# A change to a kernel

A Trainium2 kernel in raw Bass. Each change is traced through the code before it is run; then its result is given, and at the end why.

## The inputs

From the reference program:

~~~python
kernel_name = 'mk_seq_postln_d1_jaxref_r4_95c1f3'
~~~

The reference program's inputs, by name, type and shape:

~~~text
L0_attn_x: float32 [8, 1024, 256]
L0_attn_w_q: float32 [256, 256]
L0_attn_s_q: float32 []
L0_attn_b_q: float32 [256]
L0_attn_w_k: float32 [256, 256]
L0_attn_s_k: float32 []
L0_attn_b_k: float32 [256]
L0_attn_w_v: float32 [256, 256]
L0_attn_s_v: float32 []
L0_attn_b_v: float32 [256]
L0_attn_w_o: float32 [256, 256]
L0_attn_s_o: float32 []
L0_attn_b_o: float32 [256]
L0_ffn_w_gate: float32 [704, 256]
L0_ffn_w_up: float32 [704, 256]
L0_ffn_w_down: float32 [256, 704]
~~~

## The kernel

This version passes the check below. Parts that the changes do not touch are left out, as marked.

~~~python
import itertools
import math
from contextlib import ExitStack
from dataclasses import dataclass
from typing import Callable
import concourse.bass as bass
from concourse import mybir
F32 = mybir.dt.float32
F32R = mybir.dt.float32r
BF16 = mybir.dt.bfloat16
ALU = mybir.AluOpType
ACT = mybir.ActivationFunctionType
AX = mybir.AxisListType
P = 128
BANK = 512
NB, S, H = 8, 1024, 256
T = NB * S
# ... lines 18 to 20 left out
HC = H // P
GH = 4
NG = NH // GH
AV = 32
GP = GH // 2
# ... lines 26 to 29 left out
DV = D + 1
# ... lines 31 to 35 left out
RING = 3
PR = 3
PAIRS = 3
LOADS = 16 * 4 * SLOTS
NGR = NB * NG
QH = S // BANK
# ... lines 42 to 64 left out
class At:
# ... lines 66 to 69 left out
    def lin(self, a, c=0):
        return a * self.k + c if self.r is None else self.r * (a * self.u) + (a * self.k + c)
# ... lines 72 to 77 left out
    def ok(self, n):
        return self.r is not None or 0 <= self.k < n
def steps(eng, first, lo, hi, last, unroll):
# ... lines 81 to 86 left out
    for k in range(hi, last):
# ... lines 88 to 106 left out
def max_column(u):
    half, pair, t = max_tile_at(u)
    return (half * GP + pair) * (S // P) + t
# ... lines 110 to 126 left out
                                                                             q=BQ)
            for b in range(P // BQ):
                sp.dma_start(rows[:, :, b, :], self.mrow[b * BQ:(b + 1) * BQ, part].bitcast(F32)
                             ).then_inc(self.arrived, 16)
def build(nc, x, w_q, s_q, b_q, w_k, s_k, b_k, w_v, s_v, b_v, w_o, s_o, b_o, w_gate, w_up, w_down, out):
    x_tok = x.rearrange("b s h -> (b s) h")
    out_tok = out.rearrange("b s h -> (b s) h")
    qk_dram = nc.dram_tensor("qk_parts", [2, 2, NB, H, S], F32, kind="Internal").ap()
    ctx_dram = nc.dram_tensor("ctx_raw", [NG, P, T], F32, kind="Internal").ap()
    rden_dram = nc.dram_tensor("rden", [NH, T], F32, kind="Internal").ap()
    with ExitStack() as ctx:
        sb = lambda name, shape, dt=F32: ctx.enter_context(nc.sbuf_tensor(name, shape, dt))
        sem = lambda name: ctx.enter_context(nc.semaphore(name))
        local = lambda inner: lambda name, shape, dt=F32: inner.enter_context(nc.sbuf_tensor(name, shape, dt))
        ps = ctx.enter_context(nc.psum_tensor("ps", [P, 8, BANK], F32))
        ident = sb("ident", [P, P])
        wT = sb("wT", [P, 2, HC, H])
        s_all = sb("s_all", [P, 4])
        b_col = sb("b_col", [P, 2, HC])
        b_row = sb("b_row", [P, 2, H])
        amax_w = sb("amax_w", [P, 3, 8 * H // BLK])
        rcp_w = sb("rcp_w", [P, 3, 8 * H // BLK])
        numbers = sb("numbers", [P, 4])
        qs = sb("qs", [P, RING, GP, S], F32R)
        ks = sb("ks", [P, RING, GP, S], F32R)
        stack_in = [sem(f"stack_in{j}") for j in range(RING)]
        negmax = sb("negmax", [P, RING, MU])
        turned_rows = sb("turned_rows", [P, MU])
        mrow = sb("mrow", [P, 2, MU], F32R)
        craw = sb("craw", [P, QH, BANK])
        sums = sb("sums", [GH * SB, QH, BANK // SB])
        maxima_out = MaximaOut(turned_rows, mrow, sem("mrow_turned"), sem("mrow_parted"), sem("mrow_in"))
        qk_stored = [sem(f"qk_stored{j}") for j in range(2)]
        craw_ready = sem("craw_ready")
        craw_stored = [sem(f"craw_stored{j}") for j in range(QH)]
        rden_ready = sem("rden_ready")
        rden_stored = sem("rden_stored")
        c_in = [sem(f"c_in{j}") for j in range(PAIRS)]
        x_in = [sem(f"x3_in{j}") for j in range(PAIRS)]
        weights_in = [sem(f"weights_in{j}") for j in range(4)]
        qk_consts_in = [sem(f"qk_consts_in{j}") for j in range(2)]
        vo_consts_in = sem("vo_consts_in")
        ffn_w_in = [sem(f"ffn_w_in{j}") for j in range(3)]
        qk_float = sem("qk_float")
        v_ready = sem("v_ready")
        wt_psum = sem("wt_psum")
        wt_ready = sem("wt_ready")
        wt_split = sem("wt_split")
        scales_done = sem("scales_done")
        with ExitStack() as inner:
            sbi = local(inner)
            vals = sbi("vals", [P, NTILES, NH, DV])
            first = project(nc, sbi, sem, x_tok, (w_q, w_k, w_v, w_o), (s_q, s_k, s_v, s_o), (b_q, b_k, b_v, b_o),
                            (w_gate, w_up, w_down), amax_w, rcp_w, scales_done, qk_dram, vals, ps, ident, wT, s_all, b_col, b_row, numbers, weights_in, qk_consts_in,
                            vo_consts_in, qs, ks, stack_in, negmax, maxima_out, qk_stored, qk_float,
                            v_ready)
        cin = sb("cin", [P, PAIRS, 2, HC, 2 * P])
        xin = sb("xin3", [P, PAIRS, 2, H])
        wguT = sb("wguT", [P, 2, HC, 2 * I], F32R)
        wdT = sb("wdT", [P, (I + P - 1) // P, H])
        buffers = feed_buffers(sb)
# ... lines 188 to 193 stand in the diff
        with ExitStack() as inner:
            second = attend(nc, local(inner), sem, room, qk_dram, vals, ctx_dram, rden_dram, ps, ident,
# ... lines 196 to 202 stand in the diff
                first.sync(sp)
                second.sync(sp)
                third.sync(sp, range(TILES_RUN))
            @block.gpsimd
            def _(pool):
                first.gpsimd(pool)
                second.gpsimd(pool)
                third.gpsimd(pool, range(TILES_RUN))
            @block.tensor
            def _(pe):
                first.tensor(pe)
                second.tensor(pe)
                third.tensor(pe, range(FILL, TILES_RUN))
            @block.scalar
            def _(act):
                first.scalar(act)
                second.scalar(act)
                third.scalar(act, range(FILL, TILES_RUN))
            @block.vector
            def _(dve):
                first.vector(dve)
                second.vector(dve)
                third.vector(dve, range(FILL, TILES_RUN))
def project(nc, sb, sem, x_tok, ws, ss, bs, ffn_ws, amax_w, rcp_w, scales_done, qk_dram, vals, ps, ident, wT, s_all, b_col, b_row, numbers, weights_in,
            qk_consts_in, vo_consts_in, qs, ks, stack_in, negmax, maxima_out, qk_stored, qk_float, v_ready):
    C = BANK
    NCH = T // C
    TJ = C // P
    MAX_FROM = S // C + 3
    MAX_PER = 4
    TURN = MAX_FROM + MU // MAX_PER
    LAST = NTILES - S // P
    MX, QK, VV = 2, 4, 6
    w_nat = (vals[:, LAST:].rearrange("p t h d -> p (t h d)")[:, 0:4 * HC * H]
             .rearrange("p (m c h) -> p m c h", m=4, c=HC))
    xh = qs[:, 2].rearrange("p j n -> p (j n)").rearrange("p (s c n) -> p s c n", s=2, c=HC)
    wqk = sb("wqk", [P, 2, 2, HC, H], F32R)
    xin = sb("xin", [P, 2, TJ, H])
    xT = sb("xT", [P, 2, HC, C])
    xl = sb("xl", [P, 2, HC, C], F32R)
    qf = sb("qf", [P, 2, C])
    parts = sb("parts", [P, 2, 4, 2, C], F32R)
    stage = sb("stage", [P, 8 * H])
    stage_in = sem("stage_in")
    halfmax = sb("halfmax", [P, 2, 2, MU])
    ident_zero = sem("ident_zero")
    ident_ready = sem("ident_ready")
    numbers_ready = sem("numbers_ready")
    v_ones = sem("v_ones")
    wT_psum = sem("wT_psum")
    wT_ready = sem("wT_ready")
    w_split = sem("w_split")
    x_in = [sem(f"x_in{j}") for j in range(2)]
    xT_psum = sem("xT_psum")
    xT_ready = sem("xT_ready")
    xh_ready = sem("xh_ready")
    x_split = sem("x_split")
    qk_psum = sem("qk_psum")
    qk_split = sem("qk_split")
    ones_ready = sem("ones_ready")
    v_psum = sem("v_psum")
# ... lines 264 to 287 left out
    def sync(sp):
# ... lines 289 to 296 left out
        def first_groups(i):
            for group, first in ((0, S // C), (1, TURN - 4)):
# ... lines 299 to 302 left out
                if first <= i.k < first + len(PARTS_Q):
                    for side, stack in enumerate((qs, ks)):
# ... lines 305 to 313 left out
        for i in chunks():
# ... lines 315 to 318 left out
            for m in range(4):
                sp.wait_ge(qk_split, i.lin(4, m + 1))
                half = qk_dram[m // 2].rearrange("t b (c p) n -> b c p t n", p=P)
                half = half[bass.ds(i.turn(2, 1), 1), m % 2, :, :, i.slot(2) * C:(i.slot(2) + 1) * C]
                sp.dma_start(half.rearrange("b p t n -> (b p) t n"),
                             parts[:, i.slot(2), m].bitcast(F32)).then_inc(qk_stored[i.slot(2)], 16)
    def gpsimd(pool):
        nc.gpsimd.memset(ident[:, :], 0.0).then_inc(ident_zero, 1)
        pool.wait_ge(ident_zero, 1)
        nc.gpsimd.affine_select(out=ident[:, :], in_=ident[:, :], compare_op=ALU.not_equal, fill=1.0, base=0,
# ... lines 329 to 338 left out
        for n, value in enumerate((EPS, -0.5, 1e-12, FLAT)):
            nc.gpsimd.memset(numbers[:, n:n + 1], value).then_inc(numbers_ready, 1)
        pool.wait_ge(v_ones, 1)
        pool.wait_ge(numbers_ready, 4)
        for half in range(2):
            top = half * HALF
            nc.gpsimd.memset(ks[top + P // 4:top + HALF, :, :, :].bitcast(F32), 1.0).then_inc(ones_ready, 1)
# ... lines 346 to 349 left out
    def tensor(pe):
        def weights_by_input(m):
# ... lines 352 to 354 left out
            for c in range(HC):
                for o in range(HC):
                    last = nc.tensor.transpose(ps[:, w_bank(m), c * H + o * P:c * H + (o + 1) * P],
                                               w_nat[:, m, o, c * P:(c + 1) * P], ident[:, :])
            last.then_inc(wT_psum, 1)
        def transpose_x(i):
            pe.wait_ge(x_in[i.slot(2)], i.turn(2, 16, 16))
            wait(pe, xT_ready, i.lin(1))
            for c in range(HC):
                for j in range(TJ):
                    last = nc.tensor.transpose(ps[:, c, j * P:(j + 1) * P],
                                               xin[:, i.slot(2), j, c * P:(c + 1) * P], ident[:, :])
            last.then_inc(xT_psum, 1)
        def max_unit(i, k):
# ... lines 369 to 375 left out
            for half in range(2):
                rows = slice(half * HALF, half * HALF + KR)
                last = nc.tensor.matmul(ps[:, MX + half, :], qs[rows, group, pair, t * P:(t + 1) * P],
                                        ks[rows, group, pair, bank * BANK:(bank + 1) * BANK],
                                        start=True, stop=True)
            last.then_inc(max_psum, 1)
        def queries_and_keys(i, m):
            wait(pe, qk_float, i.lin(4, m - 1))
            for n, (a, b) in enumerate(PROJECTED):
# ... lines 385 to 387 left out
                for c in range(HC):
                    last = nc.tensor.matmul(ps[:, QK + m % 2, :], wqk[:, a, m // 2, c, (m % 2) * P:(m % 2 + 1) * P],
                                            x_half[:, i.slot(2), c, :], start=n == 0 and c == 0,
                                            stop=n == len(PROJECTED) - 1 and c == HC - 1)
            last.then_inc(qk_psum, 1)
        def values(i, j):
            if j % 2 == 0:
                wait(pe, v_ready, i.lin(2, j // 2 - 1))
            for c in range(HC):
                last = nc.tensor.matmul(ps[:, VV + j // 2, (j % 2) * H:(j % 2 + 1) * H],
                                        xT[:, i.slot(2), c, j * P:(j + 1) * P], wT[:, 0, c, :],
                                        start=c == 0, stop=c == HC - 1)
            if j % 2 == 1:
                last.then_inc(v_psum, 1)
# ... lines 402 to 406 left out
        for i in chunks():
# ... lines 408 to 416 left out
            if i.k == 0:
# ... lines 418 to 421 left out
                values(i, 0)
            else:
                values(i, 0)
                queries_and_keys(i, 1)
            max_unit(i, 1)
            values(i, 1)
            queries_and_keys(i, 2)
            max_unit(i, 2)
            if i.k < NCH - 1:
                values(i, 2)
            queries_and_keys(i, 3)
            max_unit(i, 3)
            if i.k == NCH - 1:
                values(i, 2)
            values(i, 3)
        pe.wait_ge(max_read, MU + LEAD)
        pe.wait_ge(v_ones, 2)
    def scalar(act):
        def copy_xT(i):
            act.wait_ge(xT_psum, i.lin(1, 1))
            if i.plus(2).ok(NCH):
# ... lines 443 to 479 left out
    def vector(dve):
# ... lines 481 to 519 left out
        def values(i, n):
            dve.wait_ge(v_psum, i.lin(2, n + 1))
            for j in (2 * n, 2 * n + 1):
                last = nc.vector.scalar_tensor_tensor(
                    out=vals[:, i.k * TJ + j, :, 0:D],
                    in0=ps[:, VV + n, (j % 2) * H:(j % 2 + 1) * H].rearrange("p (h d) -> p h d", d=D),
                    scalar=s_all[:, 2:3], in1=b_row[:, 0].rearrange("p (h d) -> p h d", d=D),
                    op0=ALU.mult, op1=ALU.add)
            last.then_inc(v_ready, 1)
# ... lines 529 to 531 left out
        for i in chunks():
# ... lines 533 to 536 left out
            if 0 < i.k < NCH - 1:
                split_x(i.plus(1))
            split_qk(i, 0)
            take_max(i, 1)
            split_qk(i, 1)
            if i.k == 0:
                split_x(i.plus(1))
                dve.wait_ge(vo_consts_in, 64)
                dve.wait_ge(wT_psum, 3)
            if i.k == NTILES // TJ - S // C:
                dve.wait_ge(wT_psum, 4)
            values(i, 0)
            take_max(i, 2)
            split_qk(i, 2)
            take_max(i, 3)
            if i.k == TURN - 1:
                whole_max(0, S // P, MU)
            split_qk(i, 3)
            values(i, 1)
            weight_scales(scale_job(i.plus(-1)))
        whole_max(1, LEAD // GH, MU + LEAD)
    return Programs(sync, gpsimd, tensor, scalar, vector)
def ffn_weight_jobs(wgu, wd):
    np_ = wgu.shape[0]
    return [(wgu[:, 0].rearrange("p j (n e) -> p (j n) e", e=BLK), np_, 8 * H // BLK),
            (wgu[:, 1].rearrange("p j (n e) -> p (j n) e", e=BLK), np_, 8 * H // BLK),
            (wd[:, :, :].rearrange("p c (n e) -> p (c n) e", e=BLK), P, HC * I // BLK)]
def invert_sums(nc, dve, i, sums, craw_stored, rden_ready):
    for qh in range(QH):
        dve.wait_ge(craw_stored[qh], i.lin(32, 32))
    nc.vector.reciprocal(sums[:, :, :], sums[:, :, :]).then_inc(rden_ready, 1)
def store_rden(sp, i, rden_dram, sums, rden_ready, rden_stored):
    sp.wait_ge(rden_ready, i.lin(1, 1))
    n = i.lin(1)
    for qh in range(QH):
        dst = rden_dram[bass.ds((n % NG) * GH, GH), bass.ds((n // NG) * S + qh * BANK, BANK)]
        sp.dma_start(dst.rearrange("h (s n) -> h s n", s=SB), sums[:, qh]).then_inc(rden_stored, 16)
def load_context(sp, i, ctx_dram, rden_dram, cin, c_in):
    n = (i.k // 2) % PAIRS
    raw = ctx_dram.rearrange("(c g) (h a) t -> c (g h) a t", c=HC, a=AV)[:, :, 0:D, :]
    rden = rden_dram.rearrange("(c h) t -> c h t", c=HC)
    for c in range(HC):
        sp.dma_start(cin[:, n, 0, c], raw[c, :, :, bass.ds(i.lin(P), 2 * P)]).then_inc(c_in[n], 16)
        sp.dma_start(cin[:, n, 1, c], rden[c, :, bass.ds(i.lin(P), 2 * P)].unsqueeze(1)
                     .to_broadcast([NH // HC, D, 2 * P])).then_inc(c_in[n], 16)
def load_x(sp, i, x_tok, xin, x_in):
    n = (i.k // 2) % PAIRS
    sp.dma_start(xin[:, n], x_tok[bass.ds(i.lin(P), 2 * P), :].rearrange("(j p) h -> p j h", p=P)
                 ).then_inc(x_in[n], 16)
def load_stack(eng, i, side, j, qk_dram, stack, stack_in):
    n = i.slot(RING)
    groups = qk_dram[side].rearrange("t b (g j a d) n -> t (b g) a d j n", d=D, a=2, j=GP)
    part = (PARTS_Q, PARTS_K)[side][j]
    for half in range(2):
        src = groups[part, bass.ds(i.lin(1), 1), half].rearrange("x d j n -> (x d) j n")
        at = half * HALF + j * D
        eng.dma_start(stack[at:at + D, n].bitcast(F32), src).then_inc(stack_in[n], 16)
def load_stacks(eng, i, qk_dram, qs, ks, stack_in):
    for side, stack in enumerate((qs, ks)):
        for j in range(len(PARTS_Q)):
            load_stack(eng, i, side, j, qk_dram, stack, stack_in)
# ... lines 598 to 604 stand in the diff
    MX, SC, PV = 0, 4, 7
    WB = I // 8
    FQ_PER_GROUP = 8
    FQ_STEPS = 6 * (2 * len(MIDS) + 5)
    prob = room[:, :].rearrange("p (r h n) -> p r h n", r=PR, h=GH)
    wgu = sb("wgu", [WB, 2, 8, H])
    max_psum = sem("max_psum")
    max_read = sem("max_read")
    score_psum = sem("score_psum")
    prob_ready = sem("prob_ready")
    pv_done = sem("pv_done")
    fq_chain = sem("fq_chain")
    def projections_done(eng):
        for j in range(2):
            eng.wait_ge(qk_stored[j], 64 * (T // BANK // 2))
        eng.wait_ge(v_ready, 2 * (T // BANK))
    BARE = (NGR - 1) * ST - AHEAD
# ... lines 622 to 629 stand in the diff
    def paired(i, s):
        return number(i, s) > BARE
    def score_order(i, s):
        return ALONE_ORDER if paired(i, s) else SCORE_ORDER
    def score_bank(i, s, n):
        if paired(i, s):
            return BARE_BANKS[((number(i, s) - BARE - 1) * GH + n) % len(BARE_BANKS)]
        return SC + (number(i, s) * GH + n) % SRING
    def prob_slot(i, s):
        return (i.k * ST + s) % PR
    def scores_due(i, s, n):
        return s * GH + n - (len(BARE_BANKS) if paired(i, s) else SRING) + 1
    def items():
        for g in range(1, NGR):
            for u in range(LEAD if g == 1 else 0, MU):
                yield g, u
    item = {which: n for n, which in enumerate(items())}
    def groups():
        return (At(None, k, RING) for k in range(-1, NGR))
    def maxima(i, s):
        if s < ST - AHEAD:
            return i.plus(1), 2 * (s + AHEAD)
        return i.plus(2), 2 * (s - (ST - AHEAD))
    def sync(sp):
        projections_done(sp)
        def store(i, qh):
            sp.wait_ge(craw_ready, i.lin(QH, qh + 1))
            n = i.lin(1)
            sp.dma_start(ctx_dram[bass.ds(n % NG, 1), :, bass.ds((n // NG) * S + qh * BANK, BANK)]
                         .rearrange("a p n -> (a p) n"), craw[:, qh]).then_inc(craw_stored[qh], 16)
            if qh == 0:
                wait(sp, rden_stored, i.lin(16 * QH))
            sp.dma_start(sums[:, qh], craw[D:P:AV, qh, :].rearrange("h (s n) -> h s n", s=SB)
                         ).then_inc(craw_stored[qh], 16)
        for i in groups():
            if i.ok(NGR - 2):
                wait(sp, pv_done, i.lin(ST))
                load_stacks(sp, i.plus(2), qk_dram, qs, ks, stack_in)
            if i.k == 0:
                for j in range(2):
                    sp.dma_start(wgu[:, j], ffn_ws[j].rearrange("(j p) h -> p j h", p=WB)).then_inc(ffn_w_in[j], 16)
                sp.dma_start(wd[:, :, :], ffn_ws[2].rearrange("(c p) i -> p c i", p=P)).then_inc(ffn_w_in[2], 16)
            if i.plus(-1).ok(NGR):
                store_rden(sp, i.plus(-1), rden_dram, sums, rden_ready, rden_stored)
            if i.ok(NGR):
                store(i, 0)
            if i.ok(NGR - 1):
                maxima_out.into_stack(sp, qs, i.plus(1))
            if i.k == NGR - 3:
                for qh in range(QH):
# ... lines 680 to 686 stand in the diff
                store(i, 1)
    def tensor(pe):
        def max_due(i, u):
            if u == 0:
                pe.wait_ge(stack_in[i.slot(RING)], i.turn(RING, LOADS, LOADS))
            wait(pe, max_read, item[i.k, u] - 1)
        def max_bank(i, u, bank):
            half, pair, t = max_tile_at(u)
            rows = slice(half * HALF, half * HALF + KR)
            return nc.tensor.matmul(ps[:, MX + 2 * (item[i.k, u] % 2) + bank, :],
                                    qs[rows, i.slot(RING), pair, t * P:(t + 1) * P],
                                    ks[rows, i.slot(RING), pair, bank * BANK:(bank + 1) * BANK],
                                    start=True, stop=True)
        def score_tile(i, s, n):
            slot = i.slot(RING)
            if s == 0 and n == 0:
                pe.wait_ge(maxima_out.arrived, i.lin(ARRIVED, ARRIVED))
            wait(pe, prob_ready, i.lin(ST * GH, scores_due(i, s, n)))
            if number(i, s) == BARE + 1 and n == 0:
                pe.wait_ge(max_read, len(item))
            if i.k == 0 and s * GH + n < SRING:
                pe.wait_ge(qk_float, 4 * (T // BANK) - 1 + n % 2)
                pe.wait_ge(v_ready, 2 * (T // BANK) - 1)
            qh, kt = divmod(s, KT)
            pair, half = divmod(score_order(i, s)[n], 2)
            rows = slice(half * HALF, half * HALF + KM)
            nc.tensor.matmul(ps[:, score_bank(i, s, n), :],
                             ks[rows, slot, pair, kt * P:(kt + 1) * P],
                             qs[rows, slot, pair, qh * BANK:(qh + 1) * BANK],
                             start=True, stop=True).then_inc(score_psum, 1)
        def max_and_scores(j, u, ahead, first):
            if j is not None:
                max_due(j, u)
            for bank in range(QH):
                if j is not None:
                    last = max_bank(j, u, bank)
                    if bank == QH - 1:
                        last.then_inc(max_psum, 1)
                if ahead is not None:
                    score_tile(*ahead, first + bank)
        def values(i, s, half):
            qh, kt = divmod(s, KT)
            cols = slice(half * BANK // 2, (half + 1) * BANK // 2)
            if half == 0:
                pe.wait_ge(prob_ready, i.lin(ST * GH, (s + 1) * GH))
                if kt == 0:
                    wait(pe, craw_ready, i.lin(QH, qh))
                if i.k == 0 and s == 0:
                    pe.wait_ge(v_ready, 2 * (T // BANK))
            for h in range(GH):
                last = nc.tensor.matmul(ps[h * AV:h * AV + DV, PV, cols],
                                        vals[:, i.k // NG * KT + kt, i.k % NG * GH + h, :],
                                        prob[:, prob_slot(i, s), h, cols], start=kt == 0 and half == 0,
                                        stop=kt == KT - 1 and half == 1)
            if half == 1:
                last.then_inc(pv_done, 1)
        def weights_across(n):
            u, piece = divmod(n, PIECES)
            if not 0 <= u < 2 * HC:
                return
            m, c = divmod(u, HC)
            if n == 0:
                pe.wait_ge(fq_chain, FQ_STEPS)
            if piece == 0:
                wait(pe, wt_split, u)
            for j in (2 * piece, 2 * piece + 1):
                last = nc.tensor.transpose(ps[:, WT + j // 4, (j % 4) * WB:(j % 4 + 1) * WB],
# ... lines 754 to 759 stand in the diff
                ahead = ahead if ahead[0].ok(NGR) else None
                j, u = maxima(i, s)
                j = j if j.ok(NGR) and i.k >= 0 else None
# ... lines 763 to 775 stand in the diff
                max_and_scores(j, u + 1, ahead, 2)
                if before[0].ok(NGR):
                    values(*before, 1)
        for half in range(2):
            values(At(None, NGR - 1, RING), ST - 1, half)
    def scalar(act):
        def exps(i, s, tiles):
            wait(act, pv_done, i.lin(ST, s - (PR - 1)))
            for n in tiles:
                act.wait_ge(score_psum, i.lin(ST * GH, s * GH + n + 1))
                nc.scalar.activation(prob[:, prob_slot(i, s), score_order(i, s)[n], :],
                                     ps[:, score_bank(i, s, n), :],
                                     ACT.Exp, scale=float(D) ** -0.5).then_inc(prob_ready, 1)
        def copy_values(i, qh):
            act.wait_ge(pv_done, i.lin(ST, (qh + 1) * KT))
            wait(act, craw_stored[qh], i.lin(32))
            nc.scalar.activation(craw[:, qh], ps[:, PV, :], ACT.Copy).then_inc(craw_ready, 1)
        for i in groups():
            for s in range(ST):
                j, t = (i.plus(1), 0) if s == ST - 1 else (i, s + 1)
                before, qh = (i, s // KT - 1) if s else (i.plus(-1), QH - 1)
                if j.ok(NGR):
                    exps(j, t, range(0, GH - 1))
                if s % KT == 0 and before.ok(NGR):
# ... lines 800 to 805 stand in the diff
        copy_values(At(None, NGR - 1, RING), QH - 1)
    def vector(dve):
        def weights_across(u):
            m, c = divmod(u, HC)
            dve.wait_ge(wt_psum, u + 1)
            across = ps[:, WT:WT + 2, 0:4 * WB]
            high, low = (wguT[:, part, c, m * I:(m + 1) * I].rearrange("p (b n) -> p b n", b=2)
                         for part in range(2))
            nc.vector.tensor_copy(high, across).then_inc(wt_ready, 1)
            dve.wait_ge(wt_ready, u + 1)
            nc.vector.tensor_tensor(low, across, high.bitcast(F32), ALU.subtract).then_inc(wt_split, 1)
        for i in groups():
            if i.k < 0:
                continue
            for s in range(ST):
                if i.k == NGR - 1 and s == 4:
                    for u in range(2 * HC):
                        weights_across(u)
                if s == 4 and i.plus(-1).ok(NGR):
                    invert_sums(nc, dve, i.plus(-1), sums, craw_stored, rden_ready)
                j, first = maxima(i, s)
                for u in (first, first + 1):
                    if j.ok(NGR):
                        bank = MX + 2 * (item[j.k, u] % 2)
                        dve.wait_ge(max_psum, j.lin(MU, u + 1 - MU - LEAD))
                        nc.vector.tensor_reduce(negmax[:, j.slot(RING), max_column(u):max_column(u) + 1],
                                                ps[:, bank:bank + 2, :], AX.XY, ALU.max,
                                                negate=True).then_inc(max_read, 1)
                    if s == ST - AHEAD and u == 0 and i.ok(NGR - 1):
                        dve.wait_ge(max_read, item[i.k + 1, MU - 1] + 1)
                        maxima_out.turn(nc, dve, negmax, i.plus(1))
        fill.vector(dve, range(FILL))
    def gpsimd(pool):
        n = [0]
        group = [1]
        def link(ins):
            n[0] += 1
            ins.then_inc(fq_chain, 1)
            pool.wait_ge(fq_chain, n[0])
            if n[0] % FQ_PER_GROUP == 0:
                next_maxima()
        def next_maxima():
            maxima_out.part(nc, pool, At(None, group[0], RING))
            group[0] += 1
        next_maxima()
        projections_done(pool)
        pool.wait_ge(scales_done, 9)
        for job in range(3):
            pool.wait_ge(ffn_w_in[job], 16)
        for job, half in itertools.product(range(3), range(2)):
            w, np_, nb = ffn_weight_jobs(wgu, wd)[job]
            nb = nb // 2
            blocks = slice(half * nb, (half + 1) * nb)
            w = w[:, blocks]
            norm, mag, tmp = (f[0:np_, 0:nb * BLK].rearrange("p (n e) -> p n e", e=BLK) for f in fq)
            rcp = rcp_w[0:np_, job, blocks].unsqueeze(2).to_broadcast([np_, nb, BLK])
            scale = amax_w[0:np_, job, blocks].unsqueeze(2).to_broadcast([np_, nb, BLK])
            link(nc.gpsimd.tensor_tensor(norm, w, rcp, ALU.mult))
            link(nc.gpsimd.tensor_scalar(w, norm, 0.0, 2.0, ALU.is_gt, ALU.mult))
            link(nc.gpsimd.tensor_tensor(norm, norm, norm, ALU.mult))
            for m, (mid, gain) in enumerate(MIDS):
                dst = mag if m == 0 else tmp
# ... lines 868 to 874 left out
        while group[0] < NGR:
# ... lines 876 to 883 left out
    mv = sb("mv", [P, 2, 2])
    rstd = sb("rstd", [P, 2, 2])
    centre = sb("centre", [P, 2, 2])
    xs = sb("xs", [P, 3, NBX])
    bend_of_x = sb("bend_of_x", [P, H])
    bend_of_h = sb("bend_of_h", [P, I])
    xm = sb("xm", [P, H], BF16)
    xqT = sb("xqT", [P, 2, HC, P], F32R)
    hs = sb("hs", [P, 2, 3, NBH])
    hm = sb("hm", [P, 2, I], BF16)
    hg = sb("hg", [P, I])
    hq = sb("hq", [P, I])
    hT = sb("hT", [P, IC, P])
    fin = sb("fin", [P, 2, H])
    return xb, ctxT, stats, mv, rstd, centre, xs, bend_of_x, bend_of_h, xm, xqT, hs, hm, hg, hq, hT, fin
def feed(nc, sem, room, first_room, buffers, x_tok, ctx_dram, rden_dram, out_tok, ps, ident, wT, s_all, b_row, wguT, wd, wdT,
         wt_psum, wt_ready, wt_split, numbers, sums, craw_ready, craw_stored, rden_ready, rden_stored, cin, xin, c_in, x_in):
    NT = T // P
    IC = (I + P - 1) // P
    DN, WO, HT, GU, XT = 0, 1, 2, 4, 7
    U = 6
    NBX, NBH = H // BLK, I // BLK
    RDEN_IN, RDEN_OUT = 6, 8
    RDEN_DUE = NT - S // P - 2 * PAIRS
    def takes(room):
        taken = [0]
        def take(*shape):
            at = taken[0]
            taken[0] = at + math.prod(shape)
            part = room[:, at:taken[0]]
            return part if len(shape) == 1 else part.rearrange("p (a b) -> p a b", a=shape[0])
        return take
    take = takes(first_room)
    (xb, ctxT, stats, mv, rstd, centre, xs, bend_of_x, bend_of_h, xm, xqT, hs, hm, hg, hq, hT, fin) = buffers
    y = take(H)
    x1 = take(U, H)
    xn = take(H)
    xg = take(H)
    xq = take(H)
    take = takes(room)
    sg = take(I)
    h = take(I)
    hn = take(2, I)
    z = take(2, H)
    names = ("xb_ready ctxT_ready wo_psum wo_used mv1_ready rstd1_ready "
             "x1_ready xsum_ready xgrid_ready xq_ready xt_psum xqT_high xqT_ready xn_ready xm_ready xbend_ready hn_ready hm_ready hbend_ready gate_psum up_psum silu_ready h_made "
             "hsum_ready hgrid_ready hq_ready hT_psum hT_ready dn_psum z_used mv2_ready rstd2_ready fin_ready "
             "stats1_ready stats2_ready gx_chain gh_chain pow1_chain pow2_chain shift1_chain shift2_chain").split()
    sems = {name: sem(name) for name in names}
    stored = [sem(f"stored{j}") for j in range(2)]
    def due(eng, name, n):
        wait(eng, sems[name], min(n, NT) if isinstance(n, int) else n)
    def each(ks):
        return (At(None, k, U) for k in ks)
    def sync(sp, ks):
        def load(i):
            due(sp, "ctxT_ready", i.lin(1, 2 - 2 * PAIRS))
            load_context(sp, i, ctx_dram, rden_dram, cin, c_in)
            due(sp, "xb_ready", i.lin(1, 2 - 2 * PAIRS))
            load_x(sp, i, x_tok, xin, x_in)
        for i in each(ks):
# ... lines 945 to 951 stand in the diff
                    sp.wait_ge(craw_stored[qh], 32 * NGR)
                sp.wait_ge(rden_stored, 16 * QH * NGR)
            t = i.plus(-7)
            if t.ok(NT):
                due(sp, "fin_ready", t.lin(1, 1))
                sp.dma_start(out_tok[bass.ds(t.lin(P), P), :], fin[:, t.slot(2)]
# ... lines 958 to 971 stand in the diff
            for n0 in range(0, 2 * I, BANK):
                n1 = min(n0 + BANK, 2 * I)
                for n, (a, b) in enumerate(PRODUCTS):
                    for c in range(HC):
                        last = nc.tensor.matmul(ps[:, GU + n0 // BANK, 0:n1 - n0], xqT[:, a, c, :],
                                                wguT[:, b, c, n0:n1], start=n == 0 and c == 0,
                                                stop=n == len(PRODUCTS) - 1 and c == HC - 1)
                if n0 < I <= n1:
                    last.then_inc(sems["gate_psum"], 1)
            last.then_inc(sems["up_psum"], 1)
        def h_by_width(t):
            due(pe, "hq_ready", t.lin(1, 1))
            for c in range(IC):
                rows = min(P, I - c * P)
                last = nc.tensor.transpose(ps[0:rows, HT + c // 4, (c % 4) * P:(c % 4 + 1) * P],
                                           hq[:, c * P:c * P + rows], ident[:, :])
                if c in (3, IC - 1):
                    last.then_inc(sems["hT_psum"], 1)
        def wd_across(n):
            pe.wait_ge(wt_ready, 2 * HC + n)
            for c in (2 * n, 2 * n + 1):
                rows = min(P, I - c * P)
                for o in range(HC):
                    last = nc.tensor.transpose(ps[0:rows, DN, (c % 2) * H + o * P:(c % 2) * H + (o + 1) * P],
                                               wd[:, o, c * P:c * P + rows], ident[:, :])
            last.then_inc(wt_psum, 1)
        def down(t):
            due(pe, "z_used", t.lin(1))
            if t.k == 0:
                pe.wait_ge(wt_ready, 2 * HC + IC // 2)
            for c in range(IC):
                if c in (0, 4):
                    pe.wait_ge(sems["hT_ready"], t.lin(2, 1 + c // 4))
                rows = min(P, I - c * P)
                last = nc.tensor.matmul(ps[:, DN, 0:H], hT[0:rows, c, :], wdT[0:rows, c, :],
                                        start=c == 0, stop=c == IC - 1)
            last.then_inc(sems["dn_psum"], 1)
        def x1_by_width(t):
            due(pe, "xq_ready", t.lin(1, 1))
            due(pe, "xqT_ready", t.lin(1))
            if t.k == 0:
                pe.wait_ge(craw_ready, QH * NGR)
            for c in range(HC):
                last = nc.tensor.transpose(ps[:, XT, c * P:(c + 1) * P], xq[:, c * P:(c + 1) * P],
                                           ident[:, :])
            last.then_inc(sems["xt_psum"], 1)
        for i in each(ks):
            order = ((3, x1_by_width), (1, output_projection), (6, down), (3, gate_and_up), (5, h_by_width))
            if i.k == FILL:
                pe.wait_ge(wt_split, 2 * HC)
                order = (order[1], order[0]) + order[2:]
            for lag, stage in order:
                if lag == 6 and 0 <= i.k - FILL < IC // 2:
                    wd_across(i.k - FILL)
                if i.plus(-lag).ok(NT):
                    stage(i.plus(-lag))
    def scalar(act, ks, lags=range(8)):
        def shift(t, n, chain):
            link = Chain(act, sems[chain], 2, t)
            link(nc.scalar.activation(centre[:, n, 0:1], mv[:, n, 0:1], ACT.Copy, scale=-1.0))
            link(nc.scalar.activation(centre[:, n, 1:2], centre[:, n, 0:1], ACT.Copy, scale=rstd[:, n, 1:2]))
# ... lines 1033 to 1045 left out
        def silu(t):
# ... lines 1047 to 1049 left out
            nc.scalar.activation(sg[:, :], gate, ACT.Silu).then_inc(sems["silu_ready"], 1)
# ... lines 1051 to 1060 left out
        def bend_x(t):
# ... lines 1062 to 1066 left out
            nc.scalar.activation(xm[:, :], bend_of_x[:, :], ACT.Identity,
                                 bias=numbers[:, 3:4]).then_inc(sems["xm_ready"], 1)
        def bend_h(t):
# ... lines 1070 to 1075 left out
            nc.scalar.activation(hm[:, n], bend_of_h[:, :], ACT.Identity,
                                 bias=numbers[:, 3:4]).then_inc(sems["hm_ready"], 1)
        def copy_wd(n):
            act.wait_ge(wt_psum, 2 * HC + n + 1)
            full = 2 if (2 * n + 2) * P <= I else 1
            last = nc.scalar.activation(wdT[:, 2 * n:2 * n + full, :],
                                        ps[:, DN, 0:full * H].rearrange("p (c o) -> p c o", o=H), ACT.Copy)
            if full == 1:
                rows = I - (2 * n + 1) * P
                last = nc.scalar.activation(wdT[0:rows, 2 * n + 1, :], ps[0:rows, DN, H:2 * H], ACT.Copy)
            last.then_inc(wt_ready, 1)
# ... lines 1087 to 1091 left out
        for i in each(ks):
            for lag, stage in ((3, copy_xqT), (7, output), (2, bend_x), (4, bend_h), (3, silu), (5, copy_hT),
                               (1, x1_normal)):
                if lag in lags and i.plus(-lag).ok(NT):
# ... lines 1096 to 1098 left out
    def vector(dve, ks):
        by = lambda a: a.rearrange("p (n e) -> p n e", e=BLK)
        class Grid:
# ... lines 1102 to 1109 left out
            def scale(self):
                self.after(1)
                n = self.blocks.shape[2]
                nc.vector.scalar_tensor_tensor(out=self.blocks[:, 1], in0=self.blocks[:, 0], scalar=1.0 / 6.0,
                                               in1=numbers[:, 2:3].to_broadcast([P, n]), op0=ALU.mult,
# ... lines 1115 to 1128 left out
        for i in each(ks):
            if i.k == RDEN_IN:
                invert_sums(nc, dve, At(None, NGR - 1, U), sums, craw_stored, rden_ready)
            t1, t2, t3, t4, t6 = (i.plus(-lag) for lag in (1, 2, 3, 4, 6))
            on1, on2, on3, on4, on6 = (t.ok(NT) for t in (t1, t2, t3, t4, t6))
# ... lines 1134 to 1160 left out
            if on1:
                due(dve, "wo_psum", t1.lin(1, 1))
                due(dve, "xb_ready", t1.lin(1, 1))
                due(dve, "x1_ready", t1.lin(1))
                nc.vector.scalar_tensor_tensor(out=y[:, :], in0=ps[:, WO, 0:H], scalar=s_all[:, 3:4],
                                               in1=xb[:, t1.slot(2)], op0=ALU.mult,
                                               op1=ALU.add).then_inc(sems["wo_used"], 1)
                due(dve, "wo_used", t1.lin(1, 1))
# ... lines 1169 to 1198 left out
    def gpsimd(pool, ks):
        def power(t, n, chain, name):
            link = Chain(pool, sems[chain], 1, t)
            link(nc.gpsimd.tensor_tensor(rstd[:, n, 0:1], mv[:, n, 1:2], numbers[:, 0:1], ALU.add))
            nc.gpsimd.tensor_tensor(rstd[:, n, 1:2], rstd[:, n, 0:1], numbers[:, 1:2],
                                    ALU.pow).then_inc(sems[name], 1)
            link.close()
        for i in each(ks):
            if i.ok(NT):
                n = i.slot(2)
                pair, half = (i.k // 2) % PAIRS, i.k % 2
                pool.wait_ge(c_in[pair], i.turn(2 * PAIRS, 32 * HC, 32 * HC))
                due(pool, "wo_psum", i.lin(1, -1))
                raw, rcp = (cin[:, pair, part, :, half * P:(half + 1) * P] for part in range(2))
                nc.gpsimd.tensor_tensor(ctxT[:, n], raw, rcp,
                                        ALU.mult).then_inc(sems["ctxT_ready"], 1)
            if i.ok(NT):
                pool.wait_ge(x_in[pair], i.turn(2 * PAIRS, 16, 16))
                due(pool, "wo_used", i.lin(1, -1))
                nc.gpsimd.tensor_tensor(xb[:, i.slot(2)], xin[:, pair, half], b_row[:, 1],
                                        ALU.add).then_inc(sems["xb_ready"], 1)
            t = i.plus(-1)
            if t.ok(NT):
# ... lines 1222 to 1225 left out
            if t.ok(NT):
# ... lines 1227 to 1233 left out
            if t.ok(NT):
# ... lines 1235 to 1244 left out
            if t.ok(NT):
# ... lines 1246 to 1268 left out
~~~

## The check

Each version is built for the chip and then run in the instruction-level simulator with its race detector on. The run must end, and the outputs must be finite and agree with the reference within bounds. A version can fail by a data race, a semaphore race, a deadlock, NaN or inf, wrong values, a read of memory that it has not written, or a refusal by the build. The simulator fills memory that was never written with NaN and refuses most reads of bytes that still belong to an earlier tile. The race detector takes semaphore waits and drains, with what follows from them, as order. Queue order serves between TensorE's matmuls and transposes, except in the row-tile case below; on another engine it does not order a compute instruction's write after an earlier compute instruction's read, whatever the distance. It also counts as data races, when nothing orders them, two engines on one PSUM bank and 32-partition quadrant, reads included; two matmuls from different row tiles of one tiling mode into one bank and quadrant; and two Pool instructions in which different Q7 cores both read or both write the same 16 partitions, the cores being counted from each operand's start partition. A wait on an engine's compute instruction covers its earlier compute instructions. Most reads of SBUF or PSUM bytes last written under another tensor's name are refused, padding included.

## Change 1, to the kernel above

~~~diff
--- before.py
+++ after.py
@@ -188,6 +188,7 @@
         room = sb("room", [P, PR * GH * BANK])
         fq = sb("fq", [P, 3 * 4 * H])
         wd = sb("wd", [P, HC, I])
+        spare = sb("spare", [P, 1])
         third = feed(nc, sem, room, fq, buffers, x_tok, ctx_dram, rden_dram, out_tok, ps, ident, wT, s_all, b_row,
                      wguT, wd, wdT, wt_psum, wt_ready, wt_split, numbers, sums, craw_ready, craw_stored, rden_ready, rden_stored,
                      cin, xin, c_in, x_in)
@@ -196,7 +197,7 @@
                             (w_gate, w_up, w_down), amax_w, rcp_w, scales_done, ffn_w_in, wguT, wdT, qs, ks, stack_in,
                             negmax, maxima_out, qk_stored, qk_float, v_ready, wt_ready, wt_split, craw, sums,
                             craw_ready, craw_stored, rden_ready, rden_stored, x_tok, cin, xin, c_in, x_in,
-                            [fq[:, j * 4 * H:(j + 1) * 4 * H] for j in range(3)], wd, wt_psum, third)
+                            [fq[:, j * 4 * H:(j + 1) * 4 * H] for j in range(3)], wd, wt_psum, numbers, spare, third)
         with nc.Block() as block:
             @block.sync
             def _(sp):
@@ -598,7 +599,7 @@
 def attend(nc, sb, sem, room, qk_dram, vals, ctx_dram, rden_dram, ps, ident, ffn_ws, amax_w, rcp_w,
            scales_done, ffn_w_in, wguT, wdT, qs, ks, stack_in, negmax, maxima_out, qk_stored, qk_float, v_ready, wt_ready, wt_split, craw, sums,
            craw_ready, craw_stored, rden_ready, rden_stored, x_tok, cin, xin, c_in, x_in, fq, wd,
-           wt_psum, fill):
+           wt_psum, numbers, spare, fill):
     KT = S // P
     ST = QH * KT
     SRING = 3
@@ -622,8 +623,8 @@
     BARE_BANKS = (0, 2, 3, 4)
     WT = 5
     PIECES = 4
-    WEIGHTS_AT = 2 * (BARE + 1)
-    FILL_PE = {(NGR - 1) * ST + 4: 1, (NGR - 1) * ST + 7: 2}
+    FILL_PE = {(NGR - 1) * ST + 2: (1, 0), (NGR - 1) * ST + 3: (1, 1),
+               (NGR - 1) * ST + 6: (2, 0), (NGR - 1) * ST + 7: (2, 1)}
     FILL_ACT = {(NGR - 1) * ST + 6: (1, 1), (NGR - 1) * ST + 8: (2, 2), (NGR - 1) * ST + 11: (2, 1)}
     def number(i, s):
         return i.k * ST + s
@@ -680,7 +681,7 @@
                     sp.wait_ge(craw_stored[qh], 32 * (NGR - NG))
                 sp.wait_ge(rden_stored, 16 * QH * (NGR - NG))
                 sp.wait_ge(pv_done, ST * (NGR - NG))
-                for n in range(0, 2 * (PAIRS - 1), 2):
+                for n in range(0, 2 * PAIRS, 2):
                     load_context(sp, At(None, n, 2), ctx_dram, rden_dram, cin, c_in)
                     load_x(sp, At(None, n, 2), x_tok, xin, x_in)
             if i.ok(NGR):
@@ -754,6 +755,7 @@
                                            wgu[:, m, j, c * P:(c + 1) * P], ident[0:WB, 0:WB])
             if piece == PIECES - 1:
                 last.then_inc(wt_psum, 1)
+        piece = [0]
         for i in groups():
             for s in range(ST - 1 if i.k < 0 else 0, ST):
                 ahead = (i.plus(1), 0) if s == ST - 1 else (i, s + 1)
@@ -763,13 +765,15 @@
                 max_and_scores(j, u, ahead, 0)
                 before = (i, s - 1) if s else (i.plus(-1), ST - 1)
                 if number(i, s) >= BARE:
-                    values(*before, 0)
-                    weights_across(2 * number(i, s) - WEIGHTS_AT)
                     max_and_scores(None, None, ahead, 2)
-                    values(*before, 1)
-                    weights_across(2 * number(i, s) + 1 - WEIGHTS_AT)
+                    for half in range(2):
+                        values(*before, half)
                     if number(i, s) in FILL_PE:
-                        fill.tensor(pe, [FILL_PE[number(i, s)]])
+                        k, c = FILL_PE[number(i, s)]
+                        fill.tensor(pe, [k], [c])
+                    else:
+                        weights_across(piece[0])
+                        piece[0] += 1
                     continue
                 if before[0].ok(NGR):
                     values(*before, 0)
@@ -800,6 +804,8 @@
                     copy_values(before, qh)
                 if j.ok(NGR):
                     exps(j, t, range(GH - 1, GH))
+                if number(i, s) == NGR * ST - 1:
+                    nc.scalar.activation(spare[:, :], numbers[:, 0:1], ACT.Silu)
                 if number(i, s) in FILL_ACT:
                     k, lag = FILL_ACT[number(i, s)]
                     fill.scalar(act, [k], [lag])
@@ -945,7 +951,7 @@
             if i.k == RDEN_OUT:
                 store_rden(sp, At(None, NGR - 1, U), rden_dram, sums, rden_ready, rden_stored)
             t = i.plus(2 * (PAIRS - 1))
-            if i.k % 2 == 0 and t.ok(NT):
+            if i.k % 2 == 0 and i.k > 0 and t.ok(NT):
                 load(t)
             if i.k == RDEN_DUE:
                 for qh in range(QH):
@@ -958,14 +964,16 @@
                              ).then_inc(stored[t.slot(2)], 16)
         for j in range(2):
             sp.wait_ge(stored[j], 16 * (NT // 2))
-    def tensor(pe, ks):
+    def tensor(pe, ks, cs=range(HC)):
         def output_projection(t):
-            due(pe, "ctxT_ready", t.lin(1, 1))
-            due(pe, "wo_used", t.lin(1))
-            for c in range(HC):
+            if 0 in cs:
+                due(pe, "ctxT_ready", t.lin(1, 1))
+                due(pe, "wo_used", t.lin(1))
+            for c in cs:
                 last = nc.tensor.matmul(ps[:, WO, 0:H], ctxT[:, t.slot(2), c, :], wT[:, 1, c, :],
                                         start=c == 0, stop=c == HC - 1)
-            last.then_inc(sems["wo_psum"], 1)
+            if HC - 1 in cs:
+                last.then_inc(sems["wo_psum"], 1)
         def gate_and_up(t):
             due(pe, "xqT_ready", t.lin(1, 1))
             due(pe, "h_made", t.lin(1))
~~~

### Trace

1. The hunks, in order.
 - Hunk 1 adds SBUF tensor `spare` [P, 1]. Hunk 2 passes `numbers` and `spare` to `attend`, and hunk 3 adds the parameters.
 - Hunk 4 drops `WEIGHTS_AT` and makes `FILL_PE` four half-steps: +2 (1,0), +3 (1,1), +6 (2,0), +7 (2,1).
 - Hunk 5 loads three context/x pairs early instead of two (`cin`, `xin`, `c_in`, `x_in`).
 - Hunk 6 adds the counter `piece`.
 - Hunk 7 reorders the PE steps from `BARE` on. All four scores come first, then both value halves, then either a fill half or one weight piece (banks WT = 5, 6; `wt_psum`).
 - Hunk 8 adds a Silu activation into `spare`.
 - Hunk 9 skips the sync load at feed k = 0.
 - Hunk 10 splits `output_projection` by c (bank WO = 1; `ctxT_ready`, `wo_used`, `wo_psum`).

2. Constants.
 - T = 8192 and NCH = 16. GH = 4, GP = 2, QH = 2, KT = 8, ST = 16.
 - `max_column` runs over 2 * 2 * 8, so MU = 32.
 - `cin` holds `NH // HC` heads times D in 128 partitions, and DV = D + 1 must fit AV = 32. So D = 16, NH = 16, NG = 4 and NGR = 32.
 - AHEAD and LEAD are left out. MAX_FROM = 5 with 4 units per chunk over chunks 5..15 gives 44 units, and `pe.wait_ge(max_read, MU + LEAD)` then gives LEAD = 12.
 - `items()` starts group 1 at LEAD, and `maxima` at s = 0 gives `2 * (s + AHEAD)`. So AHEAD = 6.
 - BARE = 31 * 16 - 6 = 490, and the last group covers numbers 496..511.

3. Hunk 1: is `spare` well placed and legal? It is 4 data bytes per partition, after `wd`, and only one ScalarE instruction writes it. Nothing reads it. The growth is small, so no space sum is needed. The printed lines name no other tensor written over it while it is in use.

4. Hunk 8: the Silu reads `numbers[:, 0:1]`. GpSimd memsets it under that name in the projection phase, and `pool.wait_ge(numbers_ready, 4)` stands there. ScalarE's own ordering behind that memset goes through the v_ready/qk chain, long before number 511. Operand types are fp32 SBUF to fp32 SBUF, which is legal for ScalarE.

5. Hunk 7, PSUM: can weight piece 0, now at number 490, hit bank 5 while an exp still reads it?
 - Number 490 is not `paired`, so its tiles use banks 4, 5, 6 through `SC + ... % SRING`.
 - At step 490 PE now issues all scores of 491 first. Tile n = 3 waits prob_ready for k = 30, s = 11: 30 * 64 + 44 + 3 - 4 + 1 = 1964 = 4 * 491.
 - That covers every exp of number 490. Bank 5 is free when the transpose issues, and this wait closes the question.

6. Hunk 7, order of scores against values: could PE wait on an exp that waits on values not yet issued?
 - At step N, score (N+1, 3) needs the last exp of N.
 - That exp waits `pv_done` >= N - 2, already issued by step N - 1.
 - `copy_values` at N = 496 comes after the exps of 496 and after tiles 0..2 of 497. It waits pv_done 496, which PE issues in step 496 after scores that need only the exps of 496. No cycle here.

7. Hunk 7, where the sixteen pieces fall (2 * HC * PIECES = 16).
 - Fill steps are 498, 499, 502 and 503; every other step from 490 takes one piece.
 - Pieces 0..7 go at 490..497, pieces 8 and 9 at 500 and 501, and pieces 10..15 at 504..509. Steps 510 and 511 give n = 16, 17, hence u = 4, which returns.
 - `wt_psum` rises after pieces 3, 7, 11 and 15: at numbers 493, 497, 505 and 509.
 - In the old text n = 2 * number - 982, so all sixteen were issued by number 498.

8. What waits for those counts? The vector program, at `i.k == NGR - 1 and s == 4`, runs `weights_across(u)` for u = 0..3 with `dve.wait_ge(wt_psum, u + 1)`. So it stands at u = 2 until PE reaches number 505, and at u = 3 until 509. Only after the loop does it reach `fill.vector(dve, range(FILL))`.

9. Hunk 10 with `FILL_PE`: what does each half-step wait for?
 - Number 498 calls `fill.tensor(pe, [1], [0])`. Only lag 1 has an ok tile, t = 0. It waits `ctxT_ready` 1, which Pool supplies. `wo_used` has target 0. The c = 0 matmul goes to bank 1, outside BARE_BANKS (0, 2, 3, 4) and WT.
 - Number 499 adds c = 1 and increments `wo_psum` to 1. Scores and values in between use other banks, so the accumulation holds.
 - Number 502 calls `fill.tensor(pe, [2], [0])`, t = 1. `due(pe, "wo_used", t.lin(1))` waits for `wo_used` >= 1.

10. Who increments `wo_used`? Only the printed vector code under `if on1:`, `.then_inc(sems["wo_used"], 1)`, at feed k = 1. Its first run is inside `fill.vector(dve, range(FILL))`. By step 8 VectorE gets there only after `wt_psum` reaches 4.
 - PE at number 502 has issued pieces 0..9, so `wt_psum` is 2.
 - VectorE holds at `wt_psum` >= 3.
 - PE holds at `wo_used` >= 1, and pieces 10 and 11 stand behind that wait on its own queue.
 The cycle closes with printed lines only. In the old order `wt_psum` was 4 before the fill of k = 2 at number 503, so that wait could be met.

11. Could another path free it? No other printed line increments `wt_psum` before `wd_across`, which belongs to the main feed. `wo_used` comes from VectorE alone. The derived AHEAD matters little: sixteen pieces before 502 would need AHEAD >= 12, against LEAD = 12 units at two per step. ScalarE's fill at number 502 (lag 1, `x1_normal`) has its waits left out and is not needed for the finding.

12. Hunks 5 and 9: is the third pair loaded exactly once?
 - n = 0, 2, 4 fill pairs 0, 1, 2 at group 29. Feed k = 0 is skipped, and k = 2 loads tile 6 into pair 0.
 - Each pair gets 64 on `c_in` and 16 on `x_in` per round, matching `i.turn(2 * PAIRS, ...)`.
 - Tiles 4 and 5 are tokens 512..767 of batch 0, stored long before under the `craw_stored` and `rden_stored` waits. These counts agree.

13. Weighing. The bank reuse at number 490, the score order and the early loads close. The PE/VectorE cycle does not: PE at number 502 waits for `wo_used`, which VectorE can give only after weight pieces that PE issues from 504 on. It holds on every schedule. The forecast is a hang near the end of the attention phase, with no earlier race found.

Verdict before the run: it deadlocks (chance of passing: 3 in 100).

### Result

The version deadlocked.

~~~text
DeadlockException: Deadlock detected!
simulate(): machine quiescent with 49 timeline(s) still parked — deadlock:
  core 0 I-1230: parked on SemWait { wait: SyncWait { sync_type: semaphore, id: 111, ant_name: Some("rden_ready"), wait_mode: sem_ge_imm, wait_value: Some(31), wait_reg: None }, receive_overhead_ns: 0 }
  core 0 I-16162: parked on SemWait { wait: SyncWait { sync_type: semaphore, id: 159, ant_name: Some("wo_used"), wait_mode: sem_ge_imm, wait_value: Some(1), wait_reg: None }, receive_overhead_ns: 29 }
  core 0 I-2009: parked on SemWait { wait: SyncWait { sync_type: semaphore, id: 160, ant_name: Some("mv1_ready"), wait_mode: sem_ge_imm, wait_value: Some(1), wait_reg: None }, receive_overhead_ns: 35 }
[cut]
~~~

## Trying a fix

Step 10 found it: I-16162 is PE at number 502, parked on `wo_used` >= 1. Sync's I-1230 wants `rden_ready` 31, also behind VectorE's weight loop; I-2009 wants `mv1_ready` 1, likely ScalarE. The message is cut. Two pieces per non-fill step finish all sixteen at 497.

~~~diff
--- before.py
+++ after.py
@@ -773,6 +773,7 @@
                         fill.tensor(pe, [k], [c])
                     else:
-                        weights_across(piece[0])
-                        piece[0] += 1
+                        for _ in range(2):
+                            weights_across(piece[0])
+                            piece[0] += 1
                     continue
                 if before[0].ok(NGR):
~~~

Numbers 490 to 497 now issue pieces 0 to 15, so `wt_psum` reaches 4 before the first fill half, and VectorE can pass its loop, invert group 30's sums and give `wo_used` before 502. Pieces 4, 8 and 12 wait for `wt_split`, which VectorE can supply, its last maxima having been issued by 489. Banks 5 and 6 stay guarded as in step 5. The left-out feed waits and a race hidden by the hang remain the risk. Chance of passing: 88 in 100.

The patched version passed the check.

The run bears the cause out: with all sixteen pieces issued before the wait at number 502, the hang is gone; no chip ran it. It cures the fault without new waits, giving up the one-piece spread: non-fill steps after 497 carry none. "I-2009 wants `mv1_ready` 1, likely ScalarE" guesses at left-out lines: its number lies between sync's and PE's, and the block lists `gpsimd` there, so Pool is likelier. No hunk was tested alone.

## Why change 1 failed

The rule is in the code: a wait whose meeting increment needs work standing behind that same wait on its own queue never ends. Before the change two pieces went out in each step from number 491, one after each value half, so the weights were finished at 498, ahead of the fill that waits for VectorE. A chip would hang too: the Trainium skill's page on debugging hangs lists unsatisfiable semaphore waits as a cause.

The trace in hindsight. The forecast was right, by the real cause. Step 10 decided it, on the piece placement of step 7, and both counts hold.

Step 2 inferred D = 16 and AHEAD = 6 from other lines, since their definitions are left out; the parked `rden_ready` wait agrees with NGR = 32. Step 4 rested ScalarE's order behind the `numbers` memset on a chain whose lines are partly left out. Step 11 named `x1_normal`, whose waits are left out, without leaning on it.

The patched version keeps `spare`, the Silu, the reordered scores and values and the three early loads. Its pass settles for the checker the doubts of steps 3 to 6 and 12.

To carry over. When work on one queue is spread over fewer or later steps, with other stages interleaved, recount how many pieces are issued before each interleaved wait, and check whether the engine that must meet that wait is itself held by the pieces still behind it.
